# A change to a kernel

A Trainium2 kernel in raw Bass. Each change is traced through the code before it is run; then its result is given, and at the end why.

## The inputs

The reference program's inputs, by name, type and shape:

~~~text
x: float32 [32, 256, 320]
ctx_2048: float32 [32, 77, 512]
L0_xattn_to_q_w: float32 [320, 320]
L0_xattn_to_k_w: float32 [512, 320]
L0_xattn_to_v_w: float32 [512, 320]
L0_xattn_to_k_object_w: float32 [512, 320]
L0_xattn_to_v_object_w: float32 [512, 320]
L0_xattn_to_k_others_w: float32 [512, 320]
L0_xattn_to_v_others_w: float32 [512, 320]
L0_xattn_to_k_ip_w: float32 [512, 320]
L0_xattn_to_v_ip_w: float32 [512, 320]
L0_xattn_to_out_w: float32 [320, 320]
L0_xattn_to_out_b: float32 [320]
L1_xattn_Wq: float32 [320, 320]
L1_xattn_Wk: float32 [320, 512]
L1_xattn_Wv: float32 [320, 512]
L1_xattn_Wk_ip: float32 [320, 512]
L1_xattn_Wv_ip: float32 [320, 512]
L1_xattn_Wo: float32 [320, 320]
L1_xattn_bo: float32 [320]
~~~

## The kernel

This version passes the check below. Lines that stand in the diff are not repeated here, as marked.

~~~python
from contextlib import ExitStack
import numpy as np
import concourse.bass as bass
from concourse import mybir
F32 = mybir.dt.float32
F32R = mybir.dt.float32r
ALU = mybir.AluOpType
ACT = mybir.ActivationFunctionType
AX = mybir.AxisListType
NB, SQ, C, L, CC = 32, 256, 320, 77, 512
H, D = 20, 16
G = H // 2
TOK = NB * SQ
N = 512
NCH = TOK // N
NU = 2 * NCH
LK = L * 2
# ... lines 18 to 48 stand in the diff
    def wait(self, *events):
        for ev in events:
            if ev is not None and self.seen.get(id(ev[0]), 0) < ev[1]:
                self.seen[id(ev[0])] = ev[1]
                self.queue.append(lambda e, ev=ev: e.wait_ge(ev[0], ev[1]))
    def do(self, fn):
        self.queue.append(fn)
    def mark(self, fn):
        self.n += 1
        self.queue.append(lambda e: fn(e).then_inc(self.sem, 1))
        return self.sem, self.n
    def play(self, eng):
        for fn in self.queue:
            fn(eng)
class Channel:
    def __init__(self, sem):
        self.sem, self.n = sem, 0
    def start(self, lane, dst, src):
        self.n += 16
        lane.do(lambda e: e.dma_start(dst, src).then_inc(self.sem, 16))
        return self.sem, self.n
def build(nc, a):
    with ExitStack() as ctx:
        def sb(name, shape, dt=F32):
# ... lines 73 to 80 stand in the diff
        XS = sb("XS", [128, 5, N], F32R)
        OS = sb("OS", [128, 5, N], F32R)
        R32 = sb("R32", [128, 3, N])
        CS = sb("CS", [128, 2, 4, LK], F32R)
        KnH = sb("KnH", [128, 3, 2, KW], F32R)
        KnL = sb("KnL", [128, 3, 2, KW], F32R)
        Kst = sb("Kst", [98, 2, G, 2, KW], F32R)
        Qst = sb("Qst", [98, 2, G, N], F32R)
        VA = sb("VA", [128, 2, 2, C])
        VR = sb("VR", [128, 2, 2, C])
        P = sb("P", [128, PR, N])
# ... lines 92 to 105 stand in the diff
            return ctx.enter_context(nc.psum_tensor(name, [128, N], F32))
        pO = [bank(f"pO{m}") for m in range(3)]
        pZ = bank("pZ")
        pR = [bank(f"pR{i}") for i in range(NR)]
        pe, act, dve, pool, sp = (Lane(sem(n)) for n in ("s_pe", "s_act", "s_dve", "s_pool", "s_sp"))
        d_const = Channel(sem("d_const"))
        d_w = Channel(sem("d_w"))
        d_x = [Channel(sem(f"d_x{i}")) for i in range(XR)]
        d_c = Channel(sem("d_c"))
        d_k = [Channel(sem(f"d_k{i}")) for i in range(2)]
        d_q = [Channel(sem(f"d_q{i}")) for i in range(2)]
        d_m = [Channel(sem(f"d_m{i}")) for i in range(2)]
        d_v = [Channel(sem(f"d_v{i}")) for i in range(2)]
        d_y = [Channel(sem(f"d_y{i}")) for i in range(XR)]
        ev = {}
        def get(*key):
            return ev.get(key if len(key) > 1 else key[0])
        free = [None] * NR
        turn = [0]
        def ring():
            b = turn[0] % NR
            turn[0] += 1
            pe.wait(free[b])
            return b
        def parts(m):
# ... lines 131 to 137 stand in the diff
            z.append(pool.mark(lambda e: e.memset(VR[:, :, :, :], 0.0)))
            dve.wait(get("const"))
            for i in range(2):
                src = neg[96:98, :].rearrange("p (o n) -> p o n", o=1).broadcast_to([2, 2 * G, KW])
                ev["Kst const"] = dve.mark(lambda e, i=i, src=src: e.tensor_copy(
                    Kst[96:98, i, :, :, :].rearrange("p g b n -> p (g b) n"), src))
            ev["pads"] = z[-1]
        def load_weight(name, l, dst, k, users):
            stage = R32[:, :, :].rearrange("p a b -> p (a b)")[:, 0:k * C].rearrange("p (k c) -> p k c", k=k)
            sp.wait(get("stage free"), get("stage free pool"))
            ev["W", name, l, "raw"] = d_w.start(sp, stage, a[f"{name}{l}"].rearrange("(k p) c -> p k c", p=128))
            act.wait(get("W", name, l, "raw"), users)
            h = act.mark(lambda e: e.activation(dst[0], stage, ACT.Copy))
            dve.wait(h, users, get("W", name, l, "raw"))
            ev["W", name, l] = dve.mark(lambda e: e.tensor_tensor(dst[1], stage, dst[0].bitcast(F32), ALU.subtract))
            ev["stage free"] = ev["W", name, l]
        def load_weight_tail(name, l, W, users):
            stage = R32[:, :, :].rearrange("p a b -> p (a b)")[:, 0:3 * C].rearrange("p (k c) -> p k c", k=3)
# ... lines 156 to 165 stand in the diff
            load_weight("Wk", l, (Wk[:, 0], Wk[:, 1]), 4, get("V pe", last, 1))
            load_weight("Wv", l, (Wv[:, 0], Wv[:, 1]), 4, get("V pe", last, 1))
            load_weight_tail("Wq", l, Wq, get("Q pe", last, 2))
        def load_o(l):
            load_weight_tail("Wo", l, Wo, get("out pe", 16 * l - 1, 2))
        def load_x(u):
            if u >= NU:
                return
            l, c, x = u // NCH, u % NCH, u % XR
            src = a["xT"] if l == 0 else a["y1"]
            sp.wait(get("stored", u - XR), get("stored", u - NCH) if l else None)
            cols = slice(c * N, c * N + N)
            d_x[x].start(sp, X32[:, x, 0:2, :], src[0:256, cols].rearrange("(k p) n -> p k n", p=128))
            ev["x", u] = d_x[x].start(sp, X32[0:64, x, 2, :], src[256:C, cols])
        def load_c(u):
            if u >= NU:
                return
            c = u % NCH
            sp.wait(get("C lo", u - 1), get("R pe", u - 3, 2))
            ev["c", u] = d_c.start(sp, C32,
                                   a["cT"][:, c * LK:c * LK + LK].rearrange("(k p) n -> p k n", p=128))
        def split_c(u):
            if u >= NU:
                return
            pool.wait(get("c", u), get("V pe", u - 1, 1))
            h = pool.mark(lambda e: e.tensor_copy(CS[:, 0], C32))
            pool.wait(h)
            ev["C lo", u] = pool.mark(lambda e: e.tensor_tensor(
                CS[:, 1], C32, CS[:, 0].bitcast(F32), ALU.subtract))
        def split_x(u):
            if u >= NU:
                return
            x = u % XR
            act.wait(get("x", u), get("Q pe", u - 1, 2))
            h = act.mark(lambda e: e.activation(XS[:, 0:2, :], X32[:, x, 0:2, :], ACT.Copy))
            t = act.mark(lambda e: e.activation(XS[0:64, 4, :], X32[0:64, x, 2, :], ACT.Copy))
            pool.wait(h, get("x", u), get("Q pe", u - 1, 2))
            ev["X lo", u] = pool.mark(lambda e: e.tensor_tensor(
                XS[:, 2:4, :], X32[:, x, 0:2, :], XS[:, 0:2, :].bitcast(F32), ALU.subtract))
# ... lines 205 to 217 stand in the diff
            pe.wait(get("C lo", u), get("W", "Wk", l))
            b = ring()
            out = pR[b][0:M, 0:LK]
            for k in range(4):
                for i, (w, s) in enumerate(SPLIT):
                    f = lambda e, k=k, w=w, s=s, i=i: e.matmul(
                        out, Wk[:, w, k, 128 * m:128 * m + M], CS[:, s, k, :],
                        start=(k == 0 and i == 0), stop=(k == 3 and i == 2))
                    if k == 3 and i == 2:
                        done = pe.mark(f)
                    else:
                        pe.do(f)
            src = out.rearrange("p (b n) -> p b n", b=2)
# ... lines 231 to 241 stand in the diff
            for j in range(4):
                nm = 3 if j < 2 else 2
                for row, src in ((0, hi), (32, lo[0]), (64, lo[1])):
                    last = ch.start(lane, dst[row:row + 32, j:j + 4 * nm - 3:4].bitcast(F32),
                                    src[32 * j:32 * j + 32, 0:nm].bitcast(F32))
            return last
        def k_stack(u):
            kb = u % 2
            sp.wait(get("Kn", u, 2), get("S pe", u - 2, 12), get("pads"))
            hi, lo = (T[:, :, :, :].rearrange("p m b n -> p m (b n)") for T in (KnH, KnL))
            ev["Kst", u] = stack(sp, d_k[kb], Kst[:, kb].rearrange("p g b n -> p g (b n)"), hi, (hi, lo))
        def V(u, b):
            l, vb = u // NCH, u % 2
            pe.wait(get("C lo", u), get("W", "Wv", l))
            r = ring()
            out = pR[r][0:L, 0:C]
            for k in range(4):
                for i, (s, w) in enumerate(SPLIT):
                    f = lambda e, k=k, w=w, s=s, i=i: e.matmul(
                        out, CS[:, s, k, b * L:b * L + L], Wv[:, w, k, :],
                        start=(k == 0 and i == 0), stop=(k == 3 and i == 2))
                    if k == 3 and i == 2:
                        ev["V pe", u, b] = pe.mark(f)
                    else:
                        pe.do(f)
            act.wait(get("V pe", u, b), get("PV", u - 2, 12))
            ev["V", u, b] = free[r] = act.mark(lambda e: e.activation(VA[0:L, vb, b, :], out, ACT.Copy))
        def v_place(u):
            vb = u % 2
            sp.wait(get("V", u, 1), get("pads"), get("PV", u - 2, 12))
            d_v[vb].start(sp, VA[L:128, vb, :, :], VA[0:CUT, vb, :, :])
            for j in range(4):
                moved = d_v[vb].start(sp, VR[32 * j:32 * j + TAIL, vb, :, :], VA[CUT:L, vb, :, :])
            pool.wait(moved, get("const"))
            for b in range(2):
# ... lines 277 to 302 stand in the diff
            ev["Qst", u] = d_q[qb].start(sp, Qst[64:96, qb, :, :].bitcast(F32), Qst[0:32, qb, :, :].bitcast(F32))
# ... lines 304 to 310 stand in the diff
                    pR[b][:, (g - g0) * LK:(g - g0 + 1) * LK], Qst[0:96, qb, g, qt * 128:qt * 128 + 128],
                    Kst[0:96, qb, g, qt // 2, 0:LK], start=(g == g0), stop=True, skip_group_check=True)
                if g == g1 - 1:
                    done = pe.mark(f)
                else:
                    pe.do(f)
            dve.wait(done, get("MT pe", u - 1))
            free[b] = ev["X", u, i] = dve.mark(lambda e: e.tensor_reduce(
                Mx[:, qt, :, g0:g1].rearrange("p h g -> p g h"),
                pR[b][:, 0:n * LK].rearrange("p (g h k) -> p g h k", h=2, k=L), AX.X, ALU.max))
        def max_rows(u):
            qb = u % 2
            pe.wait(get("X", u, 15), get("const"))
            b = ring()
            for qt in range(4):
                f = lambda e, qt=qt: e.transpose(pR[b][0:H, qt * 128:qt * 128 + 128],
                                                 Mx[:, qt, :, :].rearrange("p h g -> p (h g)"), ident[:, :])
                if qt == 3:
# ... lines 329 to 394 stand in the diff
                            pe.do(f)
                        else:
                            done = pe.mark(f)
                            for t in tiles:
                                ev["PV tile", 13 * u + t] = done
# ... lines 400 to 431 stand in the diff
            M = parts(m)
            pe.wait(get("Rg", u))
            b = ring()
            for qt in range(4):
                f = lambda e, qt=qt: e.transpose(pR[b][0:M, qt * 128:qt * 128 + 128],
                                                 Rx[:, qt, 128 * m:128 * m + M], ident[:, :])
                if qt == 3:
                    ev["R pe", u, m] = pe.mark(f)
                else:
                    pe.do(f)
            act.wait(get("R pe", u, m), get("O lo", u - 1, m), get("stage free"))
            free[b] = act.mark(lambda e: e.activation(R32[0:M, m, :], pR[b][0:M, :], ACT.Copy))
            dve.wait(free[b])
            ev["O", u, m] = dve.mark(lambda e: e.tensor_tensor(R32[0:M, m, :], pO[m][0:M, :], R32[0:M, m, :], ALU.mult))
        def split_o(u, m):
            M = parts(m)
            act.wait(get("O", u, m), get("out pe", u - 1, 2))
            s = m if m < 2 else 4
            h = act.mark(lambda e: e.activation(OS[0:M, s, :], R32[0:M, m, :], ACT.Copy))
            lane, dst = (pool, OS[:, 2 + m, :]) if m < 2 else (dve, OS[64:128, 4, :])
            lane.wait(h, get("out pe", u - 1, 2))
            ev["O lo", u, m] = lane.mark(lambda e: e.tensor_tensor(
                dst, R32[0:M, m, :], OS[0:M, s, :].bitcast(F32), ALU.subtract))
            if m == 2:
                ev["stage free"], ev["stage free pool"] = ev["O lo", u, 2], ev["O lo", u, 1]
        def out(u, m):
# ... lines 458 to 468 stand in the diff
            cols = slice(c * N, c * N + N)
            sp.wait(get("Y", u, 2))
            d_y[x].start(sp, dst[0:256, cols].rearrange("(k p) n -> p k n", p=128), X32[:, x, 0:2, :])
            ev["stored", u] = d_y[x].start(sp, dst[256:C, cols], X32[0:64, x, 2, :])
        def side(f, *args):
            if 0 <= args[0] < NU:
                f(*args)
        def steps(f, u, *args):
            return iter(f(u, *args) if 0 <= u < NU else [])
        def run(it, k):
            for _ in range(k):
                f = next(it, None)
                if f:
# ... lines 482 to 547 stand in the diff
        load_kvq(0)
        split_c(0)
        load_c(1)
        split_x(0)
        load_x(1)
        load_x(2)
        for m in range(3):
            K(0, m)
# ... lines 556 to 561 stand in the diff
        v_place(0)
        split_c(1)
        split_x(1)
        load_o(0)
        for i in range(16):
            X(0, i)
        max_rows(0)
        for u in range(NU + 1):
            period(u)
            if u == NCH - 2:
                load_kvq(1)
            if u == NCH:
                load_o(1)
        for u in range(NU - XR, NU):
            sp.wait(get("stored", u))
        block = ctx.enter_context(nc.Block())
        @block.tensor
        def _(eng):
            pe.play(eng)
        @block.scalar
        def _(eng):
            act.play(eng)
        @block.vector
        def _(eng):
            dve.play(eng)
        @block.gpsimd
        def _(eng):
            pool.play(eng)
        @block.sync
        def _(eng):
            sp.play(eng)
def kernel(**inputs):
    import concourse.bacc as _bacc
    from concourse.bass_utils import run_bass_kernel_spmd as _run
    x = np.asarray(inputs["x"])
    ctx = np.asarray(inputs["ctx_2048"])
    def dup(w):
        return np.ascontiguousarray(np.concatenate([w, w[256:320]], axis=0))
    def column(b):
# ... lines 601 to 607 stand in the diff
        "cT": np.ascontiguousarray(ctx.reshape(NB * L, CC).T),
        "Wq0": dup(w["L0_xattn_to_q_w"]),
        "Wk0": np.ascontiguousarray(w["L0_xattn_to_k_w"]),
        "Wv0": np.ascontiguousarray(w["L0_xattn_to_v_w"]),
        "Wo0": dup(w["L0_xattn_to_out_w"]),
        "Wq1": dup(w["L1_xattn_Wq"].T),
        "Wk1": np.ascontiguousarray(w["L1_xattn_Wk"].T),
        "Wv1": np.ascontiguousarray(w["L1_xattn_Wv"].T),
        "Wo1": dup(w["L1_xattn_Wo"].T),
        "bias": np.concatenate([column(w["L0_xattn_to_out_b"]), column(w["L1_xattn_bo"])], axis=1),
        "ident": ident,
# ... lines 619 to 624 stand in the diff
    aps["y1"] = nc.dram_tensor("y1", (C, TOK), F32, kind="Internal").ap()
    aps["out"] = nc.dram_tensor("out_0", (C, TOK), F32, kind="ExternalOutput").ap()
    build(nc, aps)
    r = _run(nc, [{f"in_{k}": v for k, v in arrays.items()}], core_ids=[0])
    got = r.results[0]["out_0"]
    return np.ascontiguousarray(np.asarray(got).T).reshape(NB, SQ, C)
~~~

## The check

Each version is built for the chip and then run in the instruction-level simulator with its race detector on. The run must end, and the outputs must be finite and agree with the reference within bounds. A version can fail by a data race, a semaphore race, a deadlock, NaN or inf, wrong values, a read of memory that it has not written, or a refusal by the build. The simulator fills memory that was never written with NaN and refuses most reads of bytes that still belong to an earlier tile.

## Change 1, to the kernel above

~~~diff
--- before.py
+++ after.py
@@ -18,31 +18,50 @@
 KW = 160
 CUT = 128 - L
 TAIL = L - CUT
-REM = [[0, 1, 2, 3], [4, 5, 6], [7, 8, 9]]
+REM = [[0, 1, 2, 3], [4, 5, 6, 7], [8, 9]]
+ZQ = [0, 1, 2, 3, 0, 1, 2, 3, 2, 2]
+ZC = [0, 0, 0, 0, 2, 2, 2, 2, 4, 6]
+ZQ12 = [3, 0]
 MT = [128, 128, 64]
 PR = 8
 NR = 4
 XR = 4
+ORDER = """
+K0 c c c K1 c c c S0 K2 KS c c S1 c c c c c c ZC Q0 S2 ZT Q1 S3 R0 Q2 QT QS R1 S4 R2 P0 P1 P2 V0 S5 V1 VP LC SX SC
+S6 S7 X a X a X a X a S8 X S9 X b X b X b X b S10 S11 X S12 O0 X X O1 X X O2 ST X X MX LX
+"""
 SEGS = [(0, 3), (3, 6), (6, 8), (8, 10)]
 def constants():
     ident = np.eye(128, dtype=np.float32)
-    ind = np.zeros((128, 13, 32), np.float32)
-    for g in range(G):
-        ind[:L, g, 2 * (g // 4)] = 1.0
-        ind[L:, g, 2 * (g // 4) + 1] = 1.0
-    mask = np.zeros((128, 24), np.float32)
+    ind = np.zeros((128, 14, 32), np.float32)
+    sel = np.zeros((128, H), np.float32)
+    mask = np.zeros((128, 44), np.float32)
     mask[:L, 0] = 1.0
     mask[L:, 1] = 1.0
-    for t, groups in enumerate(REM):
-        for j, g in enumerate(groups):
-            ind[32 * j:32 * j + TAIL, 10 + t, 8 + g] = 1.0
-            mask[32 * j:32 * j + TAIL, 2 + 2 * g + 1] = 1.0
+    for g in range(G):
+        ind[:L, g, ZC[g]] = 1.0
+        ind[L:, g, ZC[g] + 1] = 1.0
+        for p in range(2):
+            sel[32 * ZQ[g] + ZC[g] + p, 2 * g + p] = 1.0
+    for t in range(2):
+        for j, g in enumerate(REM[t]):
+            ind[32 * j:32 * j + TAIL, 10 + t, 4 + g] = 1.0
+            sel[32 * 3 + 4 + g, 2 * g + 1] = 1.0
+            for b in range(2):
+                mask[32 * j:32 * j + TAIL, 2 + H * b + 2 * g + 1] = 1.0
+    for b in range(2):
+        for j, g in enumerate(REM[2]):
+            block = slice(32 * (2 * b + j), 32 * (2 * b + j) + TAIL)
+            col = 12 + j if b == 0 else 4 + j
+            ind[block, 12 + b, col] = 1.0
+            sel[32 * ZQ12[b] + col, 2 * g + 1] = 1.0
+            mask[block, 2 + H * b + 2 * g + 1] = 1.0
     for p in range(2):
-        mask[(np.arange(128) // 16) % 2 == p, 22 + p] = 1.0
+        mask[(np.arange(128) // 16) % 2 == p, 42 + p] = 1.0
     neg = np.zeros((2, KW), np.float32)
     neg[0, :L] = -1.0
     neg[1, L:LK] = -1.0
-    return ident, ind.reshape(128, 13 * 32), mask, neg
+    return ident, ind.reshape(128, 14 * 32), mask, neg, sel
 class Lane:
     def __init__(self, sem):
         self.sem, self.n, self.queue, self.seen = sem, 0, [], {}
@@ -73,8 +92,8 @@
             return ctx.enter_context(nc.sbuf_tensor(name, shape, dt))
         def sem(name):
             return ctx.enter_context(nc.semaphore(name))
-        Wq = sb("Wq", [128, 6, C], F32R)
-        Wo = sb("Wo", [128, 6, C], F32R)
+        Wq = sb("Wq", [128, 3, 2 * C], F32R)
+        Wo = sb("Wo", [128, 3, 2 * C], F32R)
         Wk = sb("Wk", [128, 2, 4, C], F32R)
         Wv = sb("Wv", [128, 2, 4, C], F32R)
         X32 = sb("X32", [128, XR, 3, N])
@@ -92,14 +111,14 @@
         ZT = sb("ZT", [128, N])
         MTs = ZT[0:H, :].bitcast(F32R)
         Mx = sb("Mx", [128, 4, 2, G])
-        RM = sb("RM", [128, 4, 12])
-        Zs = sb("Zs", [128, 4, 12, 2])
+        Qt = sb("Qt", [64, N])
         Rg = sb("Rg", [128, 4, H])
         Rx = sb("Rx", [128, 4, C])
         C32 = Rx[:, :, :].rearrange("p a b -> p (a b)")[:, 0:4 * LK].rearrange("p (k n) -> p k n", k=4)
         ident = sb("ident", [128, 128])
-        ind = sb("ind", [128, 13, 32])
-        mask = sb("mask", [128, 24])
+        ind = sb("ind", [128, 14, 32])
+        mask = sb("mask", [128, 44])
+        sel = sb("sel", [128, H])
         neg = sb("neg", [128, KW])
         bias = sb("bias", [128, 2, 3])
         def bank(name):
@@ -131,7 +150,7 @@
             return MT[m]
         def load_const():
             for dst, src in ((ident[:, :], a["ident"]), (ind[:, :, :].rearrange("p a b -> p (a b)"), a["ind"]),
-                             (mask[:, :], a["mask"]), (neg[96:98, :], a["neg"]),
+                             (mask[:, :], a["mask"]), (sel[:, :], a["sel"]), (neg[96:98, :], a["neg"]),
                              (bias[:, :, :].rearrange("p a b -> p (a b)"), a["bias"])):
                 ev["const"] = d_const.start(sp, dst, src)
             z = [pool.mark(lambda e, T=T: e.memset(T[:, :, :, LK:KW].bitcast(F32), 0.0)) for T in (KnH, KnL)]
@@ -156,10 +175,12 @@
             sp.wait(get("stage free"), get("stage free pool"))
             ev["W", name, l, "raw"] = d_w.start(sp, stage, a[f"{name}{l}"].rearrange("(k p) c -> p k c", p=128))
             act.wait(get("W", name, l, "raw"), users)
-            h = act.mark(lambda e: e.activation(W[:, 0:3, :], stage, ACT.Copy))
+            h = act.mark(lambda e: e.activation(W[:, :, 0:C], stage, ACT.Copy))
             dve.wait(h, users, get("W", name, l, "raw"))
+            dve.do(lambda e: e.tensor_tensor(
+                W[:, :, C:C + 64], stage[:, :, 256:C], W[:, :, 256:C].bitcast(F32), ALU.subtract))
             ev["W", name, l] = dve.mark(lambda e: e.tensor_tensor(
-                W[:, 3:6, :], stage, W[:, 0:3, :].bitcast(F32), ALU.subtract))
+                W[:, :, C + 64:2 * C], stage[:, :, 0:256], W[:, :, 0:256].bitcast(F32), ALU.subtract))
             ev["stage free"] = ev["W", name, l]
         def load_kvq(l):
             last = 16 * l - 1
@@ -205,13 +226,19 @@
             dve.wait(t, get("x", u), get("Q pe", u - 1, 2))
             ev["X tail", u] = dve.mark(lambda e: e.tensor_tensor(
                 XS[64:128, 4, :], X32[0:64, x, 2, :], XS[0:64, 4, :].bitcast(F32), ALU.subtract))
-        def project(out, W, S, c0, M):
-            pairs = [(0, 0), (0, 2), (3, 0), (1, 1), (1, 3), (4, 1), (2, 4), (5, 4)]
+        def project(bank, W, S, m):
+            if m < 2:
+                hi, lo = 128 * m, C + 64 + 128 * m
+                pairs = [(0, hi, 0), (0, hi, 2), (0, lo, 0), (1, hi, 1), (1, hi, 3), (1, lo, 1), (2, hi, 4), (2, lo, 4)]
+            else:
+                pairs = [(0, 256, 0), (0, 256, 2), (1, 256, 1), (1, 256, 3), (2, 256, 4)]
             last = len(pairs) - 1
-            for i, (w, s) in enumerate(pairs[:last]):
-                pe.do(lambda e, i=i, w=w, s=s: e.matmul(out, W[:, w, c0:c0 + M], S[:, s, :], start=(i == 0), stop=False))
-            w, s = pairs[last]
-            return pe.mark(lambda e: e.matmul(out, W[:, w, c0:c0 + M], S[:, s, :], start=False, stop=True))
+            for i, (k, c0, s) in enumerate(pairs):
+                f = lambda e, i=i, k=k, c0=c0, s=s: e.matmul(
+                    bank[:, :], W[:, k, c0:c0 + 128], S[:, s, :], start=(i == 0), stop=(i == last))
+                if i < last:
+                    pe.do(f)
+            return pe.mark(f)
         SPLIT = [(0, 0), (0, 1), (1, 0)]
         def K(u, m):
             l, M = u // NCH, parts(m)
@@ -231,11 +258,11 @@
             act.wait(done, get("Kst", u - 1), get("const"))
             for p in range(2):
                 h = act.mark(lambda e, p=p: e.activation(
-                    KnH[0:M, m, :, p * L:p * L + L], src, ACT.Copy, scale=mask[0:M, 22 + p:23 + p]))
+                    KnH[0:M, m, :, p * L:p * L + L], src, ACT.Copy, scale=mask[0:M, 42 + p:43 + p]))
             dve.wait(h, get("Kst", u - 1), get("const"))
             for p in range(2):
                 ev["Kn", u, m] = dve.mark(lambda e, p=p: e.scalar_tensor_tensor(
-                    out=KnL[0:M, m, :, p * L:p * L + L], in0=src, scalar=mask[0:M, 22 + p:23 + p],
+                    out=KnL[0:M, m, :, p * L:p * L + L], in0=src, scalar=mask[0:M, 42 + p:43 + p],
                     in1=KnH[0:M, m, :, p * L:p * L + L].bitcast(F32), op0=ALU.mult, op1=ALU.subtract))
             free[b] = ev["Kn", u, m]
         def stack(lane, ch, dst, hi, lo):
@@ -277,26 +304,40 @@
                 for T, c0, gs in ((VA, 0, 0), (VR, 2, 2)):
                     t = T[:, vb, b, :].rearrange("p (g h d) -> p g h d", h=2, d=D)
                     if gs:
-                        w = mask[:, 2:22].rearrange("p (g h o) -> p g h o", h=2, o=1)
+                        w = mask[:, 2 + H * b:2 + H * b + H].rearrange("p (g h o) -> p g h o", h=2, o=1)
                     else:
                         w = mask[:, 0:2].rearrange("p (g h o) -> p g h o", g=1, o=1)
                     w = w.broadcast_to([128, G, 2, D])
                     ev["V ready", u] = pool.mark(lambda e, t=t, w=w: e.tensor_tensor(t, t, w, ALU.mult))
         def Q(u, m):
-            l, M, qb = u // NCH, parts(m), u % 2
+            l, qb = u // NCH, u % 2
             pe.wait(get("X lo", u), get("X tail", u), get("W", "Wq", l))
             b = ring()
-            out = pR[b][0:M, :]
-            ev["Q pe", u, m] = project(out, Wq, XS, 128 * m, M)
+            ev["Q pe", u, m] = project(pR[b], Wq, XS, m)
+            if m == 2:
+                act.wait(get("Q pe", u, m), get("Q lo", u - 1, 2), get("Q lo", u - 1, 3))
+                h = act.mark(lambda e: e.activation(Qt[:, :], pR[b][64:128, :], ACT.Copy))
+                dve.wait(h)
+                free[b] = ev["Q sum", u] = dve.mark(lambda e: e.tensor_tensor(Qt[:, :], pR[b][0:64, :], Qt[:, :], ALU.add))
+                return
             act.wait(get("Q pe", u, m), get("S pe", u - 2, 12))
             dve.wait(get("S pe", u - 2, 12))
-            for j in range(M // 32):
+            for j in range(4):
                 g = 4 * m + j
                 hi, src = Qst[0:32, qb, g, :], pR[b][32 * j:32 * j + 32, :]
                 ev["Q hi", u, m] = act.mark(lambda e, hi=hi, src=src: e.activation(hi, src, ACT.Copy))
                 dve.wait(get("Q hi", u, m))
                 free[b] = ev["Q lo", u, m] = dve.mark(lambda e, hi=hi, src=src, g=g: e.tensor_tensor(
                     Qst[32:64, qb, g, :], src, hi.bitcast(F32), ALU.subtract))
+        def q_tail(u):
+            qb = u % 2
+            act.wait(get("Q sum", u), get("S pe", u - 2, 12))
+            for j, lane in enumerate((dve, dve)):
+                hi, src = Qst[0:32, qb, 8 + j, :], Qt[32 * j:32 * j + 32, :]
+                ev["Q hi", u, 2] = act.mark(lambda e, hi=hi, src=src: e.activation(hi, src, ACT.Copy))
+                lane.wait(get("Q hi", u, 2), get("Q sum", u), get("S pe", u - 2, 12))
+                ev["Q lo", u, 2 + j] = lane.mark(lambda e, hi=hi, src=src, j=j: e.tensor_tensor(
+                    Qst[32:64, qb, 8 + j, :], src, hi.bitcast(F32), ALU.subtract))
         def q_stack(u):
             qb = u % 2
             sp.wait(get("Q hi", u, 2), get("S pe", u - 2, 12))
@@ -304,7 +345,7 @@
         def X(u, i):
             qb, qt, (g0, g1) = u % 2, i // 4, SEGS[i % 4]
             n = g1 - g0
-            pe.wait(get("Qst", u), get("Q lo", u, 2), get("Kst", u))
+            pe.wait(get("Qst", u), get("Q lo", u, 1), get("Q lo", u, 2), get("Q lo", u, 3), get("Kst", u))
             b = ring()
             for g in range(g0, g1):
                 f = lambda e, g=g: e.matmul(
@@ -329,66 +370,68 @@
                     ev["MT pe", u] = pe.mark(f)
                 else:
                     pe.do(f)
-            act.wait(get("MT pe", u), get("Zt pe", u - 1))
+            act.wait(get("MT pe", u), get("Zt pe", u - 2))
             free[b] = ev["MT", u] = act.mark(lambda e: e.activation(MTs, pR[b][0:H, :], ACT.Copy))
             sp.wait(get("MT", u), get("S pe", u - 2, 12))
             for p in range(2):
                 ev["M rows", u] = d_m[qb].start(sp, Qst[96 + p:97 + p, qb, :, :].bitcast(F32), ZT[G * p:G * p + G, :])
         def S(u, t):
             qb, i = u % 2, 13 * u + t
-            pe.wait(get("Qst", u), get("Q lo", u, 2), get("Kst", u), get("M rows", u), get("Kst const"), get("pads"))
+            pe.wait(get("Qst", u), get("Q lo", u, 1), get("Q lo", u, 2), get("Q lo", u, 3), get("Kst", u), get("M rows", u), get("Kst const"), get("pads"))
             r = ring()
             bank = pR[r]
             if t < G:
-                work = [(0, 128, t, 0, 128)]
-                rows = 128
+                work = [(0, 128, t, 0, 128, b, b * SQ) for b in range(2)]
+            elif t < G + 2:
+                work = [(32 * j, 32, g, 128, KW, b, b * SQ) for b in range(2) for j, g in enumerate(REM[t - G])]
             else:
-                work = [(32 * j, 32, g, 128, KW) for j, g in enumerate(REM[t - G])]
-                rows = 32 * len(work)
-            todo = [(b, w) for b in range(2) for w in work]
-            for n, (b, (r0, rn, g, k0, k1)) in enumerate(todo):
+                work = [(32 * (2 * b + j), 32, g, 128, KW, b, 0) for b in range(2) for j, g in enumerate(REM[2])]
+            cols = N if t < G + 2 else SQ
+            for n, (r0, rn, g, k0, k1, b, c0) in enumerate(work):
                 lhs, rhs = Kst[:, qb, g, b, k0:k1], Qst[:, qb, g, b * SQ:b * SQ + SQ]
                 if t >= G:
                     lhs, rhs = lhs.bitcast(F32), rhs.bitcast(F32)
-                f = lambda e, b=b, r0=r0, rn=rn, lhs=lhs, rhs=rhs: e.matmul(
-                    bank[r0:r0 + rn, b * SQ:b * SQ + SQ], lhs, rhs, start=True, stop=True)
-                if n == len(todo) - 1:
+                f = lambda e, c0=c0, r0=r0, rn=rn, lhs=lhs, rhs=rhs: e.matmul(
+                    bank[r0:r0 + rn, c0:c0 + SQ], lhs, rhs, start=True, stop=True)
+                if n == len(work) - 1:
                     ev["S pe", u, t] = pe.mark(f)
                 else:
                     pe.do(f)
             act.wait(get("S pe", u, t), get("PV tile", i - PR))
-            ev["P", i] = free[r] = act.mark(lambda e: e.activation(P[0:rows, i % PR, :], bank[0:rows, :], ACT.Exp,
-                                                         scale=float(D) ** -0.5))
+            ev["P", i] = free[r] = act.mark(lambda e: e.activation(
+                P[:, i % PR, 0:cols], bank[:, 0:cols], ACT.Exp, scale=float(D) ** -0.5))
         def PV(u, tiles):
             vb = u % 2
             todo = [[], [], [], []]
             for t in tiles:
                 sl = (13 * u + t) % PR
                 full = t < G
-                groups = [t] if full else REM[t - G]
-                rows = 128 if full else 32 * len(groups)
-                for b in range(2):
-                    for g in groups:
-                        V_ = VA if full else VR
-                        todo[g % 4].append((t, lambda e, g=g, b=b, V_=V_, rows=rows, sl=sl, full=full: e.matmul(
+                for g in [t] if full else REM[t - G]:
+                    for b in range(2):
+                        V_, p0 = VA if full else VR, b * SQ if t < G + 2 else 0
+                        todo[g % 4].append((t, lambda e, g=g, b=b, V_=V_, p0=p0, sl=sl, full=full: e.matmul(
                             pO[g // 4][32 * (g % 4):32 * (g % 4) + 32, b * SQ:b * SQ + SQ],
-                            V_[0:rows, vb, b, 32 * g:32 * g + 32], P[0:rows, sl, b * SQ:b * SQ + SQ],
+                            V_[:, vb, b, 32 * g:32 * g + 32], P[:, sl, p0:p0 + SQ],
                             start=(full and b == 0), stop=True, skip_group_check=True)))
-            for t in tiles:
-                sl = (13 * u + t) % PR
-                full = t < G
-                rows = 128 if full else 32 * len(REM[t - G])
-                q = t % 4 if full else 3
-                todo[q].append((t, lambda e, q=q, rows=rows, sl=sl, t=t: e.matmul(
-                    pZ[32 * q:32 * q + 32, :], ind[0:rows, t, :], P[0:rows, sl, :],
-                    start=(t < 4), stop=True, skip_group_check=True)))
-            count = sum(len(x) for x in todo)
+                if t < G + 2:
+                    q = ZQ[t] if full else 3
+                    todo[q].append((t, lambda e, q=q, sl=sl, t=t: e.matmul(
+                        pZ[32 * q:32 * q + 32, :], ind[:, t, :], P[:, sl, :],
+                        start=(t < 4), stop=True, skip_group_check=True)))
+                    todo[q].append(None)
+                else:
+                    for b, q in enumerate(ZQ12):
+                        todo[q].append((t, lambda e, q=q, sl=sl, b=b: e.matmul(
+                            pZ[32 * q:32 * q + 32, b * SQ:b * SQ + SQ], ind[:, 12 + b, :], P[:, sl, 0:SQ],
+                            start=False, stop=True, skip_group_check=True)))
+            count = sum(job is not None for x in todo for job in x)
             def step():
                 nonlocal count
                 pe.wait(get("V ready", u), get("const"), get("O", u - 1, 2), get("Z free", u - 1))
                 for q in range(4):
-                    if todo[q]:
-                        t, f = todo[q].pop(0)
+                    job = todo[q].pop(0) if todo[q] else None
+                    if job:
+                        t, f = job
                         pe.wait(get("P", 13 * u + t))
                         count -= 1
                         if count:
@@ -400,32 +443,21 @@
                                 ev["PV", u, t] = done
             return [step] * max(len(x) for x in todo)
         def z_copy(u):
-            act.wait(get("PV", u, 12), get("M rows", u))
+            act.wait(get("PV", u, 12), get("M rows", u + 1))
             ev["Z free", u] = act.mark(lambda e: e.activation(ZT[:, :], pZ[:, :], ACT.Copy))
         def z_turn(u):
             pe.wait(get("Z free", u), get("const"))
             b = ring()
             for qt in range(4):
-                f = lambda e, qt=qt: e.transpose(pR[b][:, qt * 128:qt * 128 + 128],
-                                                 ZT[:, qt * 128:qt * 128 + 128], ident[:, :])
+                f = lambda e, qt=qt: e.matmul(pR[b][:, qt * H:qt * H + H], ZT[:, qt * 128:qt * 128 + 128], sel[:, :],
+                                              start=(qt == 0), stop=True, skip_group_check=True)
                 if qt == 3:
                     ev["Zt pe", u] = pe.mark(f)
                 else:
                     pe.do(f)
-            z = pR[b][:, :].rearrange("p (q j c) -> p q j c", q=4, j=4)
-            dve.wait(get("Zt pe", u), get("R pe", u - 1, 2))
-            r = dve.mark(lambda e: e.tensor_copy(RM[:, :, :], z[:, :, 3, 8:20]))
-            zv = Zs[:, :, :, :].rearrange("p q (t j) h -> p q t j h", t=3)
-            even = z[:, :, :, 0:5:2].rearrange("p q j t -> p q t j")
-            odd = z[:, :, :, 1:6:2].rearrange("p q j t -> p q t j")
-            dve.do(lambda e: e.tensor_copy(zv[:, :, :, :, 0], even))
-            dve.wait(r)
-            s = dve.mark(lambda e: e.tensor_tensor(zv[:, :, :, :, 1], odd,
-                                                   RM[:, :, :].rearrange("p q (t j) -> p q t j", t=3), ALU.add))
-            free[b] = s
-            dve.wait(s)
-            r = dve.mark(lambda e: e.reciprocal(Rg[:, :, :].rearrange("p q (g h) -> p q g h", h=2), Zs[:, :, 0:G, :]))
-            dve.wait(r, get("C lo", u + 2))
+            dve.wait(get("Zt pe", u))
+            free[b] = r = dve.mark(lambda e: e.reciprocal(Rg[:, :, :].rearrange("p q h -> p (q h)"), pR[b][:, 0:4 * H]))
+            dve.wait(r, get("C lo", u + 2), get("R pe", u - 1, 2))
             wide = Rg[:, :, :].rearrange("p q (h o) -> p (q h) o", o=1).broadcast_to([128, 4 * H, D])
             ev["Rg", u] = dve.mark(lambda e: e.tensor_copy(Rx[:, :, :].rearrange("p q (h d) -> p (q h) d", d=D), wide))
         def R(u, m):
@@ -458,11 +490,15 @@
             l, M, x = u // NCH, parts(m), u % XR
             pe.wait(*[get("O lo", u, i) for i in range(3)], get("W", "Wo", l))
             b = ring()
-            ev["out pe", u, m] = project(pR[b][0:M, :], Wo, OS, 128 * m, M)
+            ev["out pe", u, m] = project(pR[b], Wo, OS, m)
             dve.wait(get("out pe", u, m), get("X lo", u), get("X tail", u), get("const"))
             free[b] = ev["Y", u, m] = dve.mark(lambda e: e.scalar_tensor_tensor(
                 out=X32[0:M, x, m, :], in0=pR[b][0:M, :], scalar=bias[0:M, l, m:m + 1],
                 in1=X32[0:M, x, m, :], op0=ALU.add, op1=ALU.add))
+            if m == 2:
+                dve.wait(get("Y", u, m))
+                free[b] = ev["Y", u, m] = dve.mark(lambda e: e.tensor_tensor(
+                    X32[0:64, x, 2, :], pR[b][64:128, :], X32[0:64, x, 2, :], ALU.add))
         def store(u):
             l, c, x = u // NCH, u % NCH, u % XR
             dst = a["y1"] if l == 0 else a["out"]
@@ -482,66 +518,21 @@
                     f()
         def period(u):
             n = u + 1
-            late = steps(PV, u - 1, [8, 9, 10, 11, 12])
+            pv = {"a": steps(PV, u, [0, 1, 2, 3]), "b": steps(PV, u, [4, 5, 6, 7]),
+                  "c": steps(PV, u - 1, [8, 9, 10, 11, 12])}
             maxima = iter(range(16))
-            def x():
-                i = next(maxima, None)
-                if i is not None:
-                    side(X, n, i)
-            side(K, n, 0)
-            run(late, 3)
-            side(K, n, 1)
-            run(late, 3)
-            side(S, u, 0)
-            side(K, n, 2)
-            side(k_stack, n)
-            run(late, 2)
-            side(S, u, 1)
-            run(late, 99)
-            side(z_copy, u - 1)
-            side(Q, n, 0)
-            side(S, u, 2)
-            side(z_turn, u - 1)
-            side(Q, n, 1)
-            side(S, u, 3)
-            side(R, u - 1, 0)
-            side(Q, n, 2)
-            side(q_stack, n)
-            side(R, u - 1, 1)
-            side(S, u, 4)
-            side(R, u - 1, 2)
-            for m in range(3):
-                side(split_o, u - 1, m)
-            side(V, n, 0)
-            side(S, u, 5)
-            side(V, n, 1)
-            side(v_place, n)
-            side(load_c, u + 2)
-            side(split_x, u + 2)
-            side(split_c, u + 2)
-            side(S, u, 6)
-            side(S, u, 7)
-            for f in steps(PV, u, [0, 1, 2, 3]):
-                x()
-                f()
-            side(S, u, 8)
-            x()
-            side(S, u, 9)
-            for f in steps(PV, u, [4, 5, 6, 7]):
-                x()
-                f()
-            for t in range(10, 13):
-                x()
-                side(S, u, t)
-            for m in range(3):
-                side(out, u - 1, m)
-                x()
-                x()
-            side(store, u - 1)
-            for i in maxima:
-                side(X, n, i)
-            side(max_rows, n)
-            side(load_x, u + 3)
+            jobs = {"K": (K, n), "KS": (k_stack, n), "Q": (Q, n), "QT": (q_tail, n), "QS": (q_stack, n), "V": (V, n), "VP": (v_place, n),
+                    "MX": (max_rows, n), "S": (S, u), "ZC": (z_copy, u - 1), "ZT": (z_turn, u - 1), "R": (R, u - 1),
+                    "P": (split_o, u - 1), "O": (out, u - 1), "ST": (store, u - 1), "LC": (load_c, u + 2),
+                    "LX": (load_x, u + 3), "SX": (split_x, u + 2), "SC": (split_c, u + 2)}
+            for word in ORDER.split():
+                name = word.rstrip("0123456789")
+                if name in pv:
+                    run(pv[name], 1)
+                elif name == "X":
+                    side(X, n, next(maxima))
+                else:
+                    side(*jobs[name], *(int(x) for x in [word[len(name):]] if x))
         load_const()
         load_c(0)
         load_x(0)
@@ -556,6 +547,7 @@
         k_stack(0)
         for m in range(3):
             Q(0, m)
+        q_tail(0)
         q_stack(0)
         V(0, 0)
         V(0, 1)
@@ -601,7 +593,7 @@
         out = np.zeros((128, 3), np.float32)
         out[:, 0], out[:, 1], out[0:64, 2] = b[0:128], b[128:256], b[256:320]
         return out
-    ident, ind, mask, neg = constants()
+    ident, ind, mask, neg, sel = constants()
     w = {k: np.asarray(v) for k, v in inputs.items()}
     arrays = {
         "xT": np.ascontiguousarray(x.reshape(TOK, C).T),
@@ -619,6 +611,7 @@
         "ind": ind,
         "mask": mask,
         "neg": neg,
+        "sel": sel,
     }
     nc = _bacc.Bacc("TRN2", target_bir_lowering=False, num_devices=1)
     aps = {k: nc.dram_tensor(f"in_{k}", v.shape, F32, kind="ExternalInput").ap() for k, v in arrays.items()}
~~~

### Trace

1. Hunks in order.
 - Constants: `REM` regrouped, `ZQ`/`ZC`/`ZQ12` added, `ORDER` added; `ind` 14 blocks, `mask` 44 columns, new `sel`.
 - Buffers: `Wq`, `Wo` become [128, 3, 2C]; `RM`, `Zs` removed; `Qt` [64, N] and `sel` added.
 - `load_const`: one more DMA on `d_const`.
 - `load_weight_tail`: low part written by two DVE operations.
 - `project`: takes the bank; m=2 yields two 64-row halves.
 - `K`: mask column 22 becomes 42.
 - `v_place`: mask slice per b.
 - `Q`: m=2 sums into `Qt`; new `q_tail`.
 - `X`, `S`: waits on `Q lo` 1, 2, 3; tile 12 packs both b into 256 columns.
 - `max_rows`, `z_copy`: waits shifted by one unit.
 - `PV`: rows always 128, pZ quadrants from `ZQ`, `None` entries.
 - `z_turn`: `sel` matmuls replace transposes.
 - `out`: second add for m=2. `period`: driven by `ORDER`. Prologue: `q_tail(0)`. Host: `sel` input.

2. Constants. `CUT` = 51, `TAIL` = 26. The mask has 2 + 2·20 + 2 = 44 columns: b=0 at 2..21, b=1 at 22..41, head parity at 42..43. `K` reads `mask[0:M, 42 + p:43 + p]`, which matches. Tile 12 blocks are partition 0 (b0,g8), 32 (b0,g9), 64 (b1,g8), 96 (b1,g9). The `ind` columns used, by pZ quadrant, are quadrant 0: 0,1 (t0), 2,3 (t4), 4,5 (t12, b1); quadrant 1: 0,1 (t1), 2,3 (t5). Quadrant 2 uses 0..7. Quadrant 3 uses 0..3, then 4..11 for the remainders of g=0..7, then 12,13 for t12, b0. No column is shared, and `sel` names each of them. Closed.

3. SBUF space, in bytes per partition: XS and OS 20480, R32 6144, CS 4928, KnH and KnL 7680, Kst 25600, Qst 40960, VA and VR 10240, P 16384, Wq and Wo 15360, Wk and Wv 20480, X32 24576, ZT 2048, Mx 320, Qt 2048, Rg 320, Rx 5120, ident 512, ind 1792, mask 176, sel 80, neg 640, bias 24. The total is 205912, against about 212992 usable. It fits.

4. Weight layout. `W[:, :, 0:C]` is high, `C:C + 64` is the low part of columns 256..319, and `C + 64:2 * C` is the low part of 0..255. For m=2, `c0` = 256 reads columns 256..383, which are 64 high and 64 low columns, so rows 0:64 plus rows 64:128 give the full product. For m=1, `lo` = 320 + 64 + 128 = 512, ending at 640 = 2C. Only the second DVE subtract is marked. Does its mark cover the first? The Trainium skill's TensorE page calls VectorE strict FIFO, and its VectorE page says the next operation does not start until the pipe empties, so the first has finished. Closed.

5. `S` and P slots. Tile 12 writes `bank[r0:r0 + rn, 0:SQ]` at rows 0, 32, 64, 96; ACT reads `bank[:, 0:cols]` with cols = 256, all written. `PV` reads `P[:, sl, p0:p0 + SQ]` with p0 = 0 for t=12. Tiles 10 and 11 now have four groups each, so all 128 rows are written. Is an unwritten byte read? No.

6. `PV` counts. Calls a and b give each quadrant 2 value jobs, one pZ job and a `None`: 4 steps, matching four `a` and four `b`. Call c gives 9, 8, 8, 9 entries; `ORDER` has 3+3+2+6 = 14 `c` words before `ZC`, and `next(it, None)` absorbs the excess. There are 16 `X` words for `iter(range(16))`. Slots: S3 of unit u needs tile 13u−5, which is tile 8 of u−1, complete before `ZC`. S8 needs tile 0 of u, complete after the fourth `a`; S12 needs tile 4, complete after the fourth `b`. No cycle appears.

7. Accumulation bits. pZ uses start for t=0..3, one per quadrant, ahead of any other pZ write in that quadrant's list. Tile 12's b0 goes to quadrant 3 columns 0:256 and its b1 to quadrant 0 columns 256:512, both with `start=False` on set bits, so both add. In pO, start is set only for `full and b == 0`; b=1 then finds clear bits and overwrites. Per the Trainium skill's PSUM page, clearing covers bank × quadrant, which this order respects.

8. `ZT` reuse. `z_copy(v)` waits on `M rows` of v+1, recorded by `max_rows(v+1)` at the end of period v. `max_rows(u)` waits on `Zt pe` of u−2, recorded in period u−1. Away from the first two units and the last, both keys exist when looked up. In `z_turn`, four matmuls write 80 columns of one bank with start only at qt=0; the others overwrite cleared columns. Before Rx is rewritten, `get("R pe", u - 1, 2)` is awaited. Closed.

9. `Q` with m=2. ACT reads `pR[b][64:128, :]` into `Qt[:, :]`, waiting on `Q lo` u−1 2 and 3, the last DVE readers. DVE waits on `h` and adds `pR[b][0:64, :]` to `Qt`: one PSUM and one SBUF input, legal. `out` adds `pR[b][64:128, :]` to `X32[0:64, ...]`, again only one SBUF input.

10. `q_tail` operands. `hi, src = Qst[0:32, qb, 8 + j, :], Qt[32 * j:32 * j + 32, :]`. For j=0, src starts at partition 0 and hi at 0, which is equal. For j=1, src is `Qt[32:64, :]`, starting at 32, while hi starts at 0. Both feed `e.tensor_tensor(Qst[32:64, ...], src, hi.bitcast(F32), ALU.subtract)`, and the lane is `dve` from `enumerate((dve, dve))`. Is either input in PSUM? `Qt = sb("Qt", [64, N])` and `Qst = sb(...)` are both SBUF. The corresponding subtract in `Q` escapes because its `src` is a `pR[b]` slice.

11. Does a rule forbid step 10's operands? The Trainium skill's VectorE page states that the compiler back end compares the start partitions of the SBUF inputs of `tensor_tensor` and refuses the instruction with NCC_IBIR297 when they differ. It also describes such an instruction as one that can hang together with a later Vector instruction. Here 32 and 0 differ, and no scheduling or wait alters that. The other printed two-SBUF subtracts have equal starts: `X32[0:64]` with `XS[0:64]`, `R32[0:M]` with `OS[0:M]`, and stage with W, `C32` with `CS[:, 0]` and `X32[:, x, 0:2, :]` with `XS[:, 0:2, :]` at partition 0.

12. Weighing. Layout, counts, slot reuse and the shifted waits close. The one fault is the j=1 subtract in `q_tail`, first reached at `q_tail(0)` and present in every unit. It is met at the build, ahead of any simulated race or value. The forecast is a refusal by the build over SBUF inputs that start at partitions 32 and 0.

Verdict before the run: the build refuses it (chance of passing: 9 in 100).

### Result

The version passed the check.

## Why change 1 passed

A near version failed with a data race:

~~~text
RaceCondition: Serialization hazard (Pool instruction with Q7 core 0 writing SBUF partitions 32-47 then Pool instruction with Q7 core 2 writing SBUF partitions 32-47): the earlier instruction is Pool instruction #12 and engine Pool is only synchronized with Pool instructions through #11 when the current instruction issues; two Q7 cores both reading, or both writing, the same 16 SBUF partitions at the same time can corrupt data and hang the Pool engine (seen on trn2 hardware). Make the Pool engine wait for the earlier instruction's completion before it issues the current one.
Earlier instruction:
[cut]
~~~

From that version to this one:

~~~diff
--- before.py
+++ after.py
@@ -333,5 +333,5 @@
             qb = u % 2
             act.wait(get("Q sum", u), get("S pe", u - 2, 12))
-            for j, lane in enumerate((pool, dve)):
+            for j, lane in enumerate((dve, dve)):
                 hi, src = Qst[0:32, qb, 8 + j, :], Qt[32 * j:32 * j + 32, :]
                 ev["Q hi", u, 2] = act.mark(lambda e, hi=hi, src=src: e.activation(hi, src, ACT.Copy))
~~~

The weak place is `q_tail`. In the near version its j=0 subtract ran on `pool` and wrote `Qst[32:64, qb, 8, :]`. Q7 cores are counted from the operand's start partition, so core 0 wrote partitions 32-47. The message names that writer, then a Pool instruction whose core 2 writes 32-47, which is one starting at partition 0. In the prologue that is likely the `v_place(0)` multiply on `T[:, vb, b, :]`; the message does not name the pair. Its `pool.wait(moved, get("const"))` waits for DMAs only, and Pool was synchronized only through #11, not #12. The tiles differ, but the rule, from the message, covers two cores writing the same 16 partitions.

`enumerate((dve, dve))` takes the shifted write off Pool. Every other Pool compute operand printed in full (`CS`, `XS[:, 2:4, :]`, `OS[:, 2 + m, :]`, `VA` and `VR` among them) starts at partition 0, so each core keeps its own partitions.

The j=1 subtract has SBUF inputs starting at 32 and 0. This build took it. By the Trainium skill's VectorE model the next Vector instruction is held, since its SBUF input starts in quadrant 0 while the last read began in quadrant 1: `R32` in `R(u - 1, 1)`, or `X32[0:64, ...]` in `split_x(1)` after `q_tail(0)` and in `split_x(2)` after `q_tail(1)`, where `R` is skipped. On a chip: not run.

The trace in hindsight. Step 11 went wrong. From `Qt[32 * j:32 * j + 32, :]` beside `Qst[0:32, ...]` it took it that this build would refuse the pair with the compiler back end's NCC_IBIR297. The result disagrees with that reading: the version was built and passed. Raw Bass lists such an operand pair as something that can hang with a later Vector instruction, not as one that its builder refuses. The page's `held()` test should then have been applied to the next DVE instruction, where it closes. Step 12 repeated the error.

No step asked which Q7 core serves each Pool operand, though `enumerate((dve, dve))` showed that the lane was a choice and `Qst[32:64, ...]` starts off partition 0.

Step 4 leaned on the pipe emptying, which the same page says is not a data-visibility fence; only the FIFO order supports it. The SBUF total, the `PV` counts and the 16 `X` words recount correctly.

To carry over. When a subtract over a partition-shifted slice is given to a lane, check on Pool which Q7 core serves each 16 partitions against its unwaited Pool neighbours, and on Vector apply the held-and-hang test to the next instruction before reading a back-end refusal as the verdict.
